# A change to a kernel

A Trainium2 kernel in raw Bass. Each change is traced through the code before it is run; then its result is given, and at the end why.

## The inputs

From the reference program:

~~~python
kernel_name = 'mk_dlrm_tower_d1_rec_r8_b2b877'
~~~

The reference program's inputs, by name, type and shape:

~~~text
dense_ctx: float32 [512, 16]
ids: int32 [512, 32]
tbl_0: float32 [125000, 16]
tbl_1: float32 [1250, 16]
tbl_2: float32 [125000, 16]
tbl_3: float32 [125000, 16]
tbl_4: float32 [1250, 16]
tbl_5: float32 [12500, 16]
tbl_6: float32 [1250, 16]
tbl_7: float32 [1000, 16]
tbl_8: float32 [12500, 16]
tbl_9: float32 [125000, 16]
tbl_10: float32 [1000, 16]
tbl_11: float32 [125000, 16]
tbl_12: float32 [12500, 16]
tbl_13: float32 [1000, 16]
tbl_14: float32 [1000, 16]
tbl_15: float32 [1000, 16]
tbl_16: float32 [1250, 16]
tbl_17: float32 [12500, 16]
tbl_18: float32 [125000, 16]
tbl_19: float32 [1250, 16]
tbl_20: float32 [125000, 16]
tbl_21: float32 [1000, 16]
tbl_22: float32 [1250, 16]
tbl_23: float32 [1000, 16]
tbl_24: float32 [1250, 16]
tbl_25: float32 [1250, 16]
tbl_26: float32 [1250, 16]
tbl_27: float32 [1250, 16]
tbl_28: float32 [12500, 16]
tbl_29: float32 [1000, 16]
tbl_30: float32 [1250, 16]
tbl_31: float32 [1000, 16]
W_top1: float32 [208, 512]
b_top1: float32 [512]
W_top2: float32 [512, 256]
b_top2: float32 [256]
W_top3: float32 [256, 1]
L0_rec_W0: float32 [32, 32, 64]
L0_rec_W1: float32 [32, 64, 64]
L0_rec_W2: float32 [32, 64, 64]
~~~

## The kernel

This version passes the check below.

~~~python
from contextlib import ExitStack
import numpy as np
import concourse.bass as bass
from concourse import mybir
F32 = mybir.dt.float32
I32 = mybir.dt.int32
ALU = mybir.AluOpType
ACT = mybir.ActivationFunctionType
AXIS = mybir.AxisListType
B, M, D, K = 512, 32, 16, 64
SAMPLES = [16, 24] + [32] * 6 + [24]
NP = len(SAMPLES)
START = [sum(SAMPLES[:_p]) for _p in range(NP + 1)]
C = max(SAMPLES) * D
GATHERS = [M * _n // 128 for _n in SAMPLES for _t in range(2)]
GATHERS_BEFORE = [sum(GATHERS[:_k]) for _k in range(2 * NP + 1)]
ROWS = 2 * M
DELTAS = 4
H = 32
H1, H2 = 512, 256
N1, N2 = H1 // 128, H2 // 128
EARLY = NP - 2
EARLY_COLUMNS, LATE = 2 * START[EARLY], 2 * (START[NP] - START[EARLY])
NV = 3
NZP = 3
R0_SLOTS, R1_SLOTS = 3, 3
GATHERED = 4
STAGES = [(0, 0)]
for _p in range(NP):
    STAGES.append((1, _p))
    if _p + 1 < NP:
        STAGES.append((0, _p + 1))
    if _p > 0:
        STAGES.append((2, _p - 1))
STAGES.append((2, NP - 1))
AHEAD = 2
LAYERS = [_stage for _stage in STAGES if _stage[0] > 0]
LAYERS[1:3] = [(2, 0), (1, 1)]
SELECTED = [_stage for _stage in LAYERS if _stage == (2, 0) or _stage[0] == 1 and _stage[1] < NP - 1]
BY_LOAD = [_stage for _stage in LAYERS if _stage not in SELECTED]
HALVES = 3
def pool_chunks(n, p):
    few = {(1, 0): 0, (1, 1): 0, (2, 0): 0, (2, 5): 4, (2, 6): 6, (2, 7): 6, (2, 8): 4}
    return few.get((n, p), 4 if n == 1 else 2)
def form_buffer(n, p):
    return 0 if n == 1 or p == NP - 1 else 1
def form_loads(n, p):
    return NP + 1 if (n, p) == (2, NP - 1) else p + 1
def at_once(n, p, k):
    return p > 0 and n > 0 and (n == 2 or k < 2)
def vector_units(n, p):
    if n == 0:
        return [(0, 0, 0, 4)]
    chunks = pool_chunks(n, p)
    units = [(0, 0, 0, 4), (0, 1, 0, 4), (1, 0, 0, 4 - max(0, chunks - 4))]
    if chunks < 4:
        units.append((1, 1, 0, 4 - chunks))
    return units
def pool_units(n, p):
    if n == 0:
        return []
    chunks = pool_chunks(n, p)
    first = 4 - min(4, chunks)
    units = [(1, s, s + 2) for s in range(first, 4, 2)]
    return units + [(0, s, s + 2) for s in range(4 - max(0, chunks - 4), 4, 2)]
VECTOR_AT, POOL_BEFORE, STAGE_AT = {}, {}, {}
_w = 0
for _k, _stage in enumerate(STAGES):
    if _stage == (1, 1):
        for _u in range(AHEAD):
            VECTOR_AT[2, 0, _u] = len(VECTOR_AT)
    for _u in range(AHEAD if _stage == (2, 0) else 0, len(vector_units(*_stage))):
        VECTOR_AT[(*_stage, _u)] = len(VECTOR_AT)
    POOL_BEFORE[_stage], STAGE_AT[_stage] = _w, _k
    _w += len(pool_units(*_stage))
def pool_after_q(stage, q):
    last = [k for k, unit in enumerate(pool_units(*stage)) if unit[0] == q]
    return POOL_BEFORE[stage] + last[-1] + 1 if last else None
def vector_after(stage):
    return VECTOR_AT[(*stage, len(vector_units(*stage)) - 1)] + 1
def pool_after(stage):
    return POOL_BEFORE[stage] + len(pool_units(*stage))
def build(nc, table, ids, base, w0, w0_mirror, not_twice, w12, select, dense, w_top1, b_top1, w_top2, b_top2, w_top3,
          out):
    x0_dram = nc.dram_tensor("x0_rows", (NP, 2, ROWS * C), F32).ap()
    with ExitStack() as ctx:
        def sb(name, shape, dt=F32):
            return ctx.enter_context(nc.sbuf_tensor(name, shape, dt))
        def sem(name):
            return ctx.enter_context(nc.semaphore(name))
        ids_all = sb("ids_all", [128, GATHERS_BEFORE[-1]], I32)
        table_base = sb("table_base", [128, GATHERS_BEFORE[-1]], I32)
        row_index = sb("row_index", [128, GATHERS_BEFORE[-1]], I32)
        gathered_rows = sb("gathered_rows", [128, GATHERED, max(GATHERS), D])
        h_form = sb("h_form", [128, 2, C])
        r0_forms = sb("r0_forms", [128, R0_SLOTS, 2, 4, C])
        r1_forms = sb("r1_forms", [128, R1_SLOTS, 2, 4, C])
        xj1_forms = [sb(f"xj1_forms{k}", [128, 2, C]) for k in range(2)]
        z_vector = sb("z_vector", [128, NV, 2, 4, C])
        z_pool = sb("z_pool", [128, NZP, 2, 2, C])
        z_square = sb("z_square", [128, 2, C])
        xj0_form = sb("xj0_form", [128, 2, C])
        w0_sb = sb("w0_sb", [128, 5, K])
        w0_extra = sb("w0_extra", [128, 4, K])
        fold_mask = sb("fold_mask", [128, 1])
        w12_sb = sb("w12_sb", [128, 2, 2, 8, K])
        select_sb = sb("select_sb", [128, 128])
        x_sb = [sb(f"x{n + 1}_sb", [128, C]) for n in range(3)]
        d_sums = sb("d_sums", [128, 3, B // 2])
        w_top1_sb = sb("w_top1_sb", [128, 2, H1])
        w_top2_sb = sb("w_top2_sb", [128, N1, H2])
        w_top3_sb = sb("w_top3_sb", [128, N2])
        b_top1_sb = sb("b_top1_sb", [128, N1])
        b_top2_sb = sb("b_top2_sb", [128, N2])
        spare = r0_forms[:, (NP - 3) % R0_SLOTS].rearrange("p t s c -> p (t s c)")
        spare_at = [0]
        def from_spare(columns):
            at = spare_at[0]
            spare_at[0] += columns
            return spare[:, at:at + columns]
        top_in = {pairs: from_spare(4 * (START[pairs[1]] - START[pairs[0]])).rearrange("p (f t c) -> p f t c", f=2, t=2)
                  for pairs in ((0, EARLY), (EARLY, NP))}
        hidden1 = from_spare(N1 * EARLY_COLUMNS).rearrange("p (k c) -> p k c", k=N1)
        hidden2 = from_spare(N2 * EARLY_COLUMNS).rearrange("p (k c) -> p k c", k=N2)
        late1 = from_spare(N1 * LATE).rearrange("p (k c) -> p k c", k=N1)
        late2 = from_spare(N2 * LATE).rearrange("p (k c) -> p k c", k=N2)
        xj0_last = z_square
        y_sb = h_form[0:1, 0].rearrange("o (t b) -> o t b", t=2)
        left = ctx.enter_context(nc.psum_tensor("left", [128, 2, 2, C], F32))
        result = [ctx.enter_context(nc.psum_tensor(f"result{n}", [128, C], F32)) for n in range(3)]
        y_psum = ctx.enter_context(nc.psum_tensor("y_psum", [128, B], F32))
        early_banks = [y_psum, result[0]]
        late1_psum = [left[:, 0, t, 0:2 * LATE].rearrange("p (k c) -> p k c", c=LATE) for t in range(2)]
        late2_psum = [left[:, 1, t] for t in range(2)]
        late3_psum = result[1]
        ids_loaded = sem("ids_loaded")
        w0_loaded = sem("w0_loaded")
        w12_loaded = sem("w12_loaded")
        select_loaded = sem("select_loaded")
        top_loaded = sem("top_loaded")
        w0_folded = sem("w0_folded")
        index_ready = sem("index_ready")
        rows_gathered = [[sem(f"rows_gathered_p{p}_t{t}") for t in range(2)] for p in range(NP)]
        xj0_loaded = [sem(f"xj0_loaded_t{t}") for t in range(2)]
        xj0_last_loaded = [sem(f"xj0_last_loaded_t{t}") for t in range(2)]
        left0_copied = sem("left0_copied")
        x0_stored = [[sem(f"x0_stored_p{p}_t{t}") for t in range(2)] for p in range(NP)]
        h_loaded = [sem(f"h_loaded_t{t}") for t in range(2)]
        r0_loaded = [[sem(f"r0_loaded_{k}_t{t}") for t in range(2)] for k in range(R0_SLOTS)]
        r1_loaded = [[sem(f"r1_loaded_{k}_t{t}") for t in range(2)] for k in range(R1_SLOTS)]
        xj1_loaded = [[sem(f"xj1_loaded{k}_t{t}") for t in range(2)] for k in range(2)]
        selected = sem("selected")
        left_copied = sem("left_copied")
        z_vector_ready = sem("z_vector_ready")
        z_vector_used = sem("z_vector_used")
        z_half_ready = sem("z_half_ready")
        z_pool_ready = sem("z_pool_ready")
        z_pool_used = sem("z_pool_used")
        z_square_ready = sem("z_square_ready")
        z_square_used = sem("z_square_used")
        x_ready = [sem(f"x{n + 1}_ready") for n in range(3)]
        x_summed = [sem(f"x{n + 1}_summed") for n in range(3)]
        early_in_ready = sem("early_in_ready")
        early_summed = sem("early_summed")
        early_ready = sem("early_ready")
        late_in_ready = sem("late_in_ready")
        late1_summed = sem("late1_summed")
        late2_summed = sem("late2_summed")
        late3_summed = sem("late3_summed")
        late1_by_scalar = sem("late1_by_scalar")
        late1_by_vector = sem("late1_by_vector")
        late2_by_scalar = sem("late2_by_scalar")
        late2_by_vector = sem("late2_by_vector")
        y_ready = sem("y_ready")
        y_stored = sem("y_stored")
        block = ctx.enter_context(nc.Block())
        def columns(p):
            return SAMPLES[p] * D
        def r_form(q, p, t):
            forms = r0_forms[:, p % R0_SLOTS, t] if q == 0 else r1_forms[:, p % R1_SLOTS, t]
            return forms.rearrange("p s c -> p (s c)")[:, 0:4 * columns(p)].rearrange("p (s c) -> p s c", s=4)
        def r_forms(q, p):
            forms = r0_forms[:, p % R0_SLOTS] if q == 0 else r1_forms[:, p % R1_SLOTS]
            return forms.rearrange("p t s c -> p t (s c)")[:, :, 0:4 * columns(p)].rearrange(
                "p t (s c) -> p t s c", s=4)
        def x0_rows(p, t):
            return x0_dram[p, t, 0:ROWS * columns(p)].rearrange("(r c) -> r c", r=ROWS)
        def result_of(n, p):
            return result[1] if (n, p) == (2, NP - 1) else result[n]
        def left_copies(stage, t):
            return 2 * STAGE_AT[stage] + t + 1
        @block.sync
        def _(sp):
            def store_x0(p, t):
                gathers = GATHERS[2 * p + t]
                sp.wait_ge(rows_gathered[p][t], 16 * gathers)
                for copy in range(2):
                    rows = x0_dram[p, t, M * copy * columns(p):M * (copy + 1) * columns(p)]
                    sp.dma_start(rows.rearrange("(g r d) -> r g d", r=128, d=D),
                                 gathered_rows[:, (2 * p + t) % GATHERED, 0:gathers]
                                 ).then_inc(x0_stored[p][t], 16)
            def load_h(p, t):
                sp.wait_ge(x0_stored[p][t], 32)
                if p > 0:
                    sp.wait_ge(left_copied, left_copies((0, p - 1), t))
                    sp.wait_ge(z_square_ready, 2 * (p - 1) + t + 1)
                sp.dma_start(h_form[:, t, 0:columns(p)],
                             x0_rows(p, t)[0:H].unsqueeze(1).broadcast_to([H, DELTAS, columns(p)])
                             ).then_inc(h_loaded[t], 16)
            def rotated(p, t, q):
                rows, width = x0_dram[p, t], columns(p)
                return bass.AP(tensor=rows.tensor, offset=rows.offset + (16 * q + 1) * width,
                               ap=[[width, H], [4 * width, DELTAS], [1, 4 * width]])
            def load_r0(p, t):
                if p >= R0_SLOTS:
                    sp.wait_ge(z_vector_ready, 2 * vector_after((2, p - R0_SLOTS)))
                    for n in (1, 2):
                        if pool_after_q((n, p - R0_SLOTS), 0):
                            sp.wait_ge(z_pool_ready, 2 * pool_after_q((n, p - R0_SLOTS), 0))
                sp.dma_start(r_form(0, p, t).rearrange("p s c -> p (s c)"), rotated(p, t, 0)
                             ).then_inc(r0_loaded[p % R0_SLOTS][t], 16)
            def load_r1(p, t):
                if p >= R1_SLOTS:
                    sp.wait_ge(z_vector_ready, 2 * vector_after((2, p - R1_SLOTS)))
                    sp.wait_ge(z_pool_ready, 2 * pool_after((2, p - R1_SLOTS)))
                sp.dma_start(r_form(1, p, t).rearrange("p s c -> p (s c)"), rotated(p, t, 1)
                             ).then_inc(r1_loaded[p % R1_SLOTS][t], 16)
            def load_top():
                sp.dma_start(w_top1_sb[:, 0], w_top1[0:128]).then_inc(top_loaded, 16)
                sp.dma_start(w_top1_sb[0:K + D, 1], w_top1[128:128 + K + D]).then_inc(top_loaded, 16)
                sp.dma_start(w_top2_sb[:], w_top2).then_inc(top_loaded, 16)
                sp.dma_start(w_top3_sb[:], w_top3).then_inc(top_loaded, 16)
                sp.dma_start(b_top1_sb[:], b_top1).then_inc(top_loaded, 16)
                sp.dma_start(b_top2_sb[:], b_top2).then_inc(top_loaded, 16)
            sp.dma_start(ids_all[:], ids).then_inc(ids_loaded, 16)
            for p in range(NP):
                store_x0(p, 0)
                load_h(p, 0)
                if p == 0:
                    load_r0(p, 0)
                store_x0(p, 1)
                if p > 0:
                    load_r0(p, 0)
                load_h(p, 1)
                load_r0(p, 1)
                for t in range(2):
                    load_r1(p, t)
                if p == 5:
                    load_top()
            for k, samples in enumerate((slice(0, START[EARLY]), slice(START[EARLY], B // 2))):
                sp.wait_ge(y_ready, k + 1)
                sp.dma_start(out.rearrange("(t b) o -> o t b", t=2)[:, :, samples], y_sb[:, :, samples]
                             ).then_inc(y_stored, 16)
            sp.wait_ge(y_stored, 32)
        @block.gpsimd
        def _(pool):
            rows = [(half, g) for half in range(2 * NP) for g in range(GATHERS[half])]
            def gather(first, end):
                for half, g in rows[first:end]:
                    p, t = divmod(half, 2)
                    if half >= GATHERED and g == 0:
                        before = divmod(half - GATHERED, 2)
                        pool.wait_ge(x0_stored[before[0]][before[1]], 32)
                    at = GATHERS_BEFORE[half] + g
                    nc.gpsimd.indirect_dma_start(
                        gathered_rows[:, half % GATHERED, g], None, table,
                        bass.IndirectOffsetOnAxis(ap=row_index[:, at:at + 1], axis=0)
                    ).then_inc(rows_gathered[p][t], 16)
            def products(n, p):
                for k, (q, s0, s1) in enumerate(pool_units(n, p)):
                    unit = POOL_BEFORE[n, p] + k
                    if k == 0:
                        for t in range(2):
                            pool.wait_ge(r1_loaded[p % R1_SLOTS][t], 16 * (p // R1_SLOTS + 1))
                            pool.wait_ge(r0_loaded[p % R0_SLOTS][t], 16 * (p // R0_SLOTS + 1))
                            pool.wait_ge(xj1_loaded[form_buffer(n, p)][t], 16 * form_loads(n, p))
                    if unit >= NZP:
                        pool.wait_ge(z_pool_used, unit - NZP + 1)
                    nc.gpsimd.tensor_tensor(
                        z_pool[:, unit % NZP, :, :, 0:columns(p)], r_forms(q, p)[:, :, s0:s1],
                        xj1_forms[form_buffer(n, p)][:, :, 0:columns(p)].unsqueeze(2).broadcast_to(
                            [128, 2, s1 - s0, columns(p)]), ALU.mult
                    ).then_inc(z_pool_ready, 2)
            pool.wait_ge(ids_loaded, 32)
            nc.gpsimd.tensor_tensor(row_index[:], ids_all[:], table_base[:], ALU.add).then_inc(index_ready, 1)
            pool.wait_ge(index_ready, 1)
            gather(0, GATHERS_BEFORE[4])
            for p, used in ((2, VECTOR_AT[1, 0, 1]), (3, VECTOR_AT[1, 1, 0])):
                pool.wait_ge(selected, SELECTED.index((1, p - 2)) + 1)
                for k in range(4):
                    gather(GATHERS_BEFORE[2 * p] + 4 * k, GATHERS_BEFORE[2 * p] + 4 * k + 4)
                    pool.wait_ge(z_vector_used, used + k)
            first = GATHERS_BEFORE[8]
            gather(first, first + 4)
            first += 4
            for n, p in STAGES:
                if pool_units(n, p):
                    products(n, p)
                    gathers = 4 if (n, p) == (1, 2) else 8
                    gather(first, first + gathers)
                    first += gathers
        @block.scalar
        def _(act):
            def left_free(stage, t):
                at = STAGE_AT[stage]
                if at > 0:
                    act.wait_ge(z_vector_ready, 2 * vector_after(STAGES[at - 1]) - 1 + t)
            def copy_h(p):
                for t in range(2):
                    act.wait_ge(h_loaded[t], 16 * (p + 1))
                    left_free((0, p), t)
                    h_rows = h_form[:, t, 0:columns(p)]
                    nc.scalar.activation(left[:, 1, t, 0:columns(p)], h_rows, ACT.Copy).then_inc(left_copied, 1)
                    if p > 0:
                        act.wait_ge(z_square_used, p)
                    nc.scalar.activation(z_square[:, t, 0:columns(p)], h_rows, ACT.Square).then_inc(z_square_ready, 1)
            def copy_xj1(n, p):
                for t in range(2):
                    act.wait_ge(xj1_loaded[form_buffer(n, p)][t], 16 * form_loads(n, p))
                    left_free((n, p), t)
                    nc.scalar.activation(left[:, 1, t, 0:columns(p)],
                                         xj1_forms[form_buffer(n, p)][:, t, 0:columns(p)], ACT.Copy
                                         ).then_inc(left_copied, 1)
            def relu(n, p):
                act.wait_ge(z_vector_used, vector_after((n, p)))
                if p > 0:
                    act.wait_ge(x_summed[n], p)
                    if n < 2:
                        if (n + 1, p - 1) in SELECTED:
                            act.wait_ge(selected, SELECTED.index((n + 1, p - 1)) + 1)
                        for t in range(2):
                            if n == 1 and p > 1:
                                act.wait_ge(xj0_loaded[t], 16 * (p - 1))
                            act.wait_ge(xj1_loaded[n][t], 16 * p)
                nc.scalar.activation(x_sb[n][:, 0:columns(p)], result_of(n, p)[:, 0:columns(p)], ACT.Relu
                                     ).then_inc(x_ready[n], 1)
            def sum_d(n, p, copied):
                act.wait_ge(x_ready[n], p + 1)
                for b in range(SAMPLES[p]):
                    rows = slice(D * b, D * b + D)
                    done = nc.scalar.activation(copied[:, rows], x_sb[n][:, rows], ACT.Copy,
                                                accum_out=d_sums[:, n, START[p] + b:START[p] + b + 1])
                done.then_inc(x_summed[n], 1)
            def load_xj1(n, p):
                act.wait_ge(x_ready[n - 1], p + 1)
                buffer = form_buffer(n, p)
                if form_loads(n, p) > 1:
                    before = (1, NP - 1) if (n, p) == (2, NP - 1) else (n, p - 1)
                    act.wait_ge(left_copied, left_copies(before, 1))
                    act.wait_ge(z_pool_ready, 2 * pool_after(before))
                for t in range(2):
                    rows = x_sb[n - 1][K * t + H:K * t + K, 0:columns(p)]
                    act.dma_start(xj1_forms[buffer][:, t, 0:columns(p)],
                                  rows.unsqueeze(1).broadcast_to([H, DELTAS, columns(p)])
                                  ).then_inc(xj1_loaded[buffer][t], 16)
            def load_xj0(n, p):
                act.wait_ge(x_ready[n - 1], p + 1)
                if n == 1:
                    act.wait_ge(z_square_used, NP)
                elif p > 1:
                    act.wait_ge(left0_copied, 2 * BY_LOAD.index((2, p - 1)) + 2)
                for t in range(2):
                    rows = x_sb[n - 1][K * t:K * t + H, 0:columns(p)]
                    home, loaded = (xj0_form, xj0_loaded) if n == 2 else (xj0_last, xj0_last_loaded)
                    act.dma_start(home[:, t, 0:columns(p)], rows.unsqueeze(1).broadcast_to([H, DELTAS, columns(p)])
                                  ).then_inc(loaded[t], 16)
            def copy_xj0(n, p):
                before = LAYERS[LAYERS.index((n, p)) - 1]
                for t in range(2):
                    if n == 2:
                        act.wait_ge(xj0_loaded[t], 16 * p)
                    else:
                        act.wait_ge(xj0_last_loaded[t], 16)
                    act.wait_ge(z_vector_ready, 2 * VECTOR_AT[(*before, 1)] + 1 + t)
                    home = xj0_form if n == 2 else xj0_last
                    nc.scalar.activation(left[:, 0, t, 0:columns(p)], home[:, t, 0:columns(p)], ACT.Copy
                                         ).then_inc(left0_copied, 1)
            def top_block(n, t, pairs, ready):
                samples = slice(START[pairs[0]], START[pairs[1]])
                nc.scalar.activation(top_in[pairs][K * (n % 2):K * (n % 2) + K, n // 2, t],
                                     d_sums[K * t:K * t + K, n, samples], ACT.Copy).then_inc(ready, 1)
            def y_out(pairs, bank):
                first, end = START[pairs[0]], START[pairs[1]]
                nc.scalar.activation(y_sb[:, :, first:end],
                                     bank[0:1, 0:2 * (end - first)].rearrange("o (t b) -> o t b", t=2),
                                     ACT.Copy).then_inc(y_ready, 1)
            def early_inputs():
                for n in range(3):
                    act.wait_ge(x_summed[n], EARLY)
                    for t in range(2):
                        top_block(n, t, (0, EARLY), early_in_ready)
            def early(k):
                act.wait_ge(early_summed, k + 1)
                bank = early_banks[k % 2]
                if k < N1:
                    nc.scalar.activation(hidden1[:, k], bank[:, 0:EARLY_COLUMNS], ACT.Relu,
                                         bias=b_top1_sb[:, k:k + 1]).then_inc(early_ready, 1)
                elif k < N1 + N2:
                    nc.scalar.activation(hidden2[:, k - N1], bank[:, 0:EARLY_COLUMNS], ACT.Relu,
                                         bias=b_top2_sb[:, k - N1:k - N1 + 1]).then_inc(early_ready, 1)
                else:
                    y_out((0, EARLY), bank)
            act.dma_start(table_base[:], base).then_inc(ids_loaded, 16)
            act.dma_start(w0_sb[:], w0).then_inc(w0_loaded, 16)
            act.dma_start(w0_extra[:], w0_mirror).then_inc(w0_loaded, 16)
            act.dma_start(fold_mask[:], not_twice).then_inc(w0_loaded, 16)
            act.dma_start(select_sb[:], select).then_inc(select_loaded, 16)
            act.dma_start(w12_sb[:], w12).then_inc(w12_loaded, 16)
            copy_h(0)
            relu(0, 0)
            load_xj1(1, 0)
            for p in range(NP - 1):
                if p < 2:
                    copy_xj1(1, p)
                if p > 1:
                    copy_xj0(2, p - 1)
                copy_h(p + 1)
                relu(1, p)
                if p > 0:
                    load_xj0(2, p)
                if p > 0:
                    copy_xj1(2, p - 1)
                relu(0, p + 1)
                if p + 1 == NP - 1:
                    load_xj0(1, p + 1)
                load_xj1(1, p + 1)
                if p + 1 == NP - 1:
                    copy_xj0(1, p + 1)
                if p > 1:
                    sum_d(2, p - 2, x_sb[2])
                if p > 0:
                    copy_xj1(1, p + 1)
                    if p + 1 < NP - 1:
                        if p > 1:
                            act.wait_ge(x_summed[2], p - 1)
                        sum_d(0, p + 1, x_sb[2])
                        act.wait_ge(x_summed[0], p + 2)
                    relu(2, p - 1)
                load_xj1(2, p)
            last = NP - 1
            copy_xj0(2, last - 1)
            act.wait_ge(z_vector_ready, 2 * vector_after((2, EARLY - 1)))
            act.wait_ge(z_pool_ready, 2 * pool_after((2, EARLY - 1)))
            for pairs in top_in:
                act.dma_start(top_in[pairs][K:K + D, 1], dense[:, :, START[pairs[0]]:START[pairs[1]]]
                              ).then_inc(top_loaded, 16)
            early_inputs()
            copy_xj1(2, last - 1)
            relu(1, last)
            load_xj0(2, last)
            load_xj1(2, last)
            act.wait_ge(top_loaded, 16 * 8)
            early(0)
            copy_xj0(2, last)
            for k in range(1, N1):
                early(k)
            copy_xj1(2, last)
            relu(2, last - 1)
            for n in range(2):
                act.wait_ge(x_summed[n], NP)
                for t in range(2):
                    top_block(n, t, (EARLY, NP), late_in_ready)
            for k in range(N1, N1 + N2):
                early(k)
            relu(2, last)
            act.wait_ge(x_summed[2], NP)
            top_block(2, 0, (EARLY, NP), late_in_ready)
            early(N1 + N2)
            act.wait_ge(late1_summed, 1)
            for k in range(N1 // 2):
                nc.scalar.activation(late1[:, k], late1_psum[0][:, k], ACT.Relu,
                                     bias=b_top1_sb[:, k:k + 1]).then_inc(late1_by_scalar, 1)
            act.wait_ge(late2_summed, 1)
            nc.scalar.activation(late2[:, 0], late2_psum[0][:, 0:LATE], ACT.Relu,
                                 bias=b_top2_sb[:, 0:1]).then_inc(late2_by_scalar, 1)
            act.wait_ge(late3_summed, 1)
            y_out((EARLY, NP), late3_psum)
        @block.vector
        def _(dve):
            def sum_d(n, p):
                dve.wait_ge(x_ready[n], p + 1)
                nc.vector.tensor_reduce(d_sums[:, n, START[p]:START[p + 1]],
                                        x_sb[n][:, 0:columns(p)].rearrange("p (b d) -> p b d", d=D),
                                        AXIS.X, ALU.add).then_inc(x_summed[n], 1)
            def products(n, p, k):
                j, q, s0, s1 = vector_units(n, p)[k]
                unit = VECTOR_AT[n, p, k]
                bank = 1 if n == 0 else j
                def inputs(t):
                    if n == 0:
                        dve.wait_ge(r0_loaded[p % R0_SLOTS][t], 16 * (p // R0_SLOTS + 1))
                    if n == 1 and k == 1:
                        dve.wait_ge(r1_loaded[p % R1_SLOTS][t], 16 * (p // R1_SLOTS + 1))
                    if bank == 1:
                        dve.wait_ge(left_copied, left_copies((n, p), t))
                    elif k == 0 and (n, p) in SELECTED:
                        dve.wait_ge(selected, SELECTED.index((n, p)) + 1)
                    elif k == 0:
                        dve.wait_ge(left0_copied, 2 * BY_LOAD.index((n, p)) + t + 1)
                if unit >= NV:
                    dve.wait_ge(z_vector_used, unit - NV + 1)
                if at_once(n, p, k):
                    for t in range(2):
                        inputs(t)
                    nc.vector.tensor_tensor(
                        z_vector[:, unit % NV, :, 0:s1 - s0, 0:columns(p)],
                        left[:, bank, :, 0:columns(p)].unsqueeze(2).broadcast_to([128, 2, s1 - s0, columns(p)]),
                        r_forms(q, p)[:, :, s0:s1], ALU.mult).then_inc(z_vector_ready, 2)
                    return
                def product(t, first, end):
                    return nc.vector.tensor_tensor(
                        z_vector[:, unit % NV, t, first - s0:end - s0, 0:columns(p)],
                        left[:, bank, t, 0:columns(p)].unsqueeze(1).broadcast_to([128, end - first, columns(p)]),
                        r_form(q, p, t)[:, first:end], ALU.mult)
                for t in range(2):
                    inputs(t)
                    if n == 0 and p < HALVES and t == 1:
                        product(t, s0, s0 + 2).then_inc(z_half_ready, 1)
                        product(t, s0 + 2, s1).then_inc(z_vector_ready, 1)
                    else:
                        product(t, s0, s1).then_inc(z_vector_ready, 1)
            dve.wait_ge(w0_loaded, 48)
            nc.vector.tensor_tensor(w0_sb[:, 0:3], w0_sb[:, 0:3], w0_extra[:, 0:3], ALU.add).then_inc(w0_folded, 1)
            nc.vector.scalar_tensor_tensor(w0_sb[:, 3], w0_extra[:, 3], fold_mask[:, 0:1], w0_sb[:, 3],
                                           ALU.mult, ALU.add).then_inc(w0_folded, 1)
            products(0, 0, 0)
            for p in range(NP):
                for k in range(len(vector_units(1, p))):
                    products(1, p, k)
                    if k == 1:
                        if p < 2 or p == NP - 1:
                            sum_d(0, p)
                        if p == 1:
                            sum_d(1, 0)
                        if p == NP - 1:
                            sum_d(2, p - 2)
                if p + 1 < NP:
                    products(0, p + 1, 0)
                if p == 0:
                    for k in range(AHEAD):
                        products(2, 0, k)
                else:
                    for k in range(AHEAD if p == 1 else 0, len(vector_units(2, p - 1))):
                        products(2, p - 1, k)
                        if k == (2 if p == 1 else 1):
                            sum_d(1, p)
            for k in range(len(vector_units(2, NP - 1))):
                products(2, NP - 1, k)
                if k == 1:
                    sum_d(2, NP - 2)
            sum_d(2, NP - 1)
            dve.wait_ge(x_summed[2], NP)
            nc.vector.tensor_copy(top_in[EARLY, NP][0:K, 1, 1],
                                  d_sums[K:2 * K, 2, START[EARLY]:START[NP]]).then_inc(late_in_ready, 1)
            dve.wait_ge(late1_summed, 2)
            for k in range(N1 // 2, N1):
                nc.vector.tensor_scalar(late1[:, k], late1_psum[1][:, k - N1 // 2], b_top1_sb[:, k:k + 1], 0.0,
                                        ALU.add, ALU.max).then_inc(late1_by_vector, 1)
            dve.wait_ge(late2_summed, 2)
            nc.vector.tensor_scalar(late2[:, 1], late2_psum[1][:, 0:LATE], b_top2_sb[:, 1:2], 0.0,
                                    ALU.add, ALU.max).then_inc(late2_by_vector, 1)
        @block.tensor
        def _(pe):
            def side_by_side(n, p, weights, z, first, last):
                for t in range(2):
                    done = nc.tensor.matmul(result_of(n, p)[K * t:K * t + K, 0:columns(p)], weights, z[:, t, 0:columns(p)],
                                            start=first, stop=last)
                return done
            def vector_unit(n, p, k, last=False):
                j, q, s0, s1 = vector_units(n, p)[k]
                unit = VECTOR_AT[n, p, k]
                pe.wait_ge(z_vector_ready, 2 * unit + 2)
                if k == 0 and (n, p) == (2, NP - 1):
                    pe.wait_ge(x_ready[1], NP)
                elif k == 0 and p > 0:
                    pe.wait_ge(x_ready[n], p)
                for s in range(s0, s1):
                    done = side_by_side(n, p, w12_sb[:, n - 1, j, 4 * q + s], z_vector[:, unit % NV, :, s - s0],
                                        k == 0 and s == s0, last and s == s1 - 1)
                done.then_inc(z_vector_used, 1)
            def layer0(p):
                unit = VECTOR_AT[0, p, 0]
                pe.wait_ge(z_square_ready, 2 * p + 2)
                if p > 0:
                    pe.wait_ge(x_ready[0], p)
                side_by_side(0, p, w0_sb[:, 4], z_square, True, False).then_inc(z_square_used, 1)
                if p < HALVES:
                    pe.wait_ge(z_vector_ready, 2 * unit + 1)
                    pe.wait_ge(z_half_ready, p + 1)
                for s in range(4):
                    if s == (2 if p < HALVES else 0):
                        pe.wait_ge(z_vector_ready, 2 * unit + 2)
                    done = side_by_side(0, p, w0_sb[:, s], z_vector[:, unit % NV, :, s], False, s == 3)
                done.then_inc(z_vector_used, 1)
            def pool_part(n, p):
                for k, (q, s0, s1) in enumerate(pool_units(n, p)):
                    unit = POOL_BEFORE[n, p] + k
                    pe.wait_ge(z_pool_ready, 2 * unit + 2)
                    for s in range(s0, s1):
                        done = side_by_side(n, p, w12_sb[:, n - 1, 1, 4 * q + s], z_pool[:, unit % NZP, :, s - s0],
                                            False, False)
                    done.then_inc(z_pool_used, 1)
            def select(n, p):
                pe.wait_ge(x_ready[n - 1], p + 1)
                at = LAYERS.index((n, p))
                if at > 0:
                    pe.wait_ge(z_vector_ready, 2 * (VECTOR_AT[(*LAYERS[at - 1], 1)] + 1))
                for t in range(2):
                    done = nc.tensor.matmul(left[:, 0, t, 0:columns(p)], select_sb[K * t:K * t + K],
                                            x_sb[n - 1][K * t:K * t + K, 0:columns(p)], start=True, stop=True)
                done.then_inc(selected, 1)
            def early(k):
                if k == 0:
                    pe.wait_ge(top_loaded, 16 * 8)
                    pe.wait_ge(early_in_ready, 6)
                if k == 1:
                    pe.wait_ge(x_ready[0], NP)
                if k >= 2:
                    pe.wait_ge(early_ready, k - 1)
                bank = early_banks[k % 2]
                if k < N1:
                    for half, rows in enumerate((128, K + D)):
                        done = nc.tensor.matmul(
                            bank[:, 0:EARLY_COLUMNS], w_top1_sb[0:rows, half, 128 * k:128 * k + 128],
                            top_in[0, EARLY][0:rows, half].rearrange("p t c -> p (t c)"), start=half == 0, stop=half == 1)
                elif k < N1 + N2:
                    pe.wait_ge(early_ready, N1)
                    for n in range(N1):
                        done = nc.tensor.matmul(
                            bank[:, 0:EARLY_COLUMNS], w_top2_sb[:, n, 128 * (k - N1):128 * (k - N1) + 128],
                            hidden1[:, n], start=n == 0, stop=n == N1 - 1)
                else:
                    pe.wait_ge(early_ready, N1 + N2)
                    for n in range(N2):
                        done = nc.tensor.matmul(bank[0:1, 0:EARLY_COLUMNS], w_top3_sb[:, n:n + 1],
                                                hidden2[:, n], start=n == 0, stop=n == N2 - 1)
                done.then_inc(early_summed, 1)
            def layer(n, p, after={}):
                units = len(vector_units(n, p))
                for k in range(units):
                    if k == 2:
                        pool_part(n, p)
                        for step in after.get("pool", ()):
                            step()
                    vector_unit(n, p, k, k == units - 1)
                    for step in after.get(k, ()):
                        step()
            def busy(count, bank=y_psum):
                for _ in range(count):
                    nc.tensor.matmul(bank[0:K, 0:4 * K], w0_sb[:, 0], w12_sb[:, 0, 0, 0:4], start=True, stop=True)
            pe.wait_ge(w0_loaded, 48)
            pe.wait_ge(w0_folded, 2)
            pe.wait_ge(w12_loaded, 16)
            pe.wait_ge(x0_stored[0][1], 32)
            busy(10)
            layer0(0)
            pe.wait_ge(select_loaded, 16)
            select(1, 0)
            busy(4)
            for p in range(NP - 1):
                layer(1, p)
                if p == 0:
                    select(2, 0)
                layer0(p + 1)
                if p == 0:
                    select(1, 1)
                    for k in range(AHEAD):
                        vector_unit(2, 0, k)
                elif p == 1:
                    vector_unit(2, 0, 2)
                    select(1, 2)
                    vector_unit(2, 0, 3, True)
                else:
                    layer(2, p - 1, {0: [lambda: select(1, p + 1)]} if (1, p + 1) in SELECTED else {})
            def late_top1(half):
                pe.wait_ge(late_in_ready, 4 if half == 0 else 6)
                rows = 128 if half == 0 else K + D
                for k in range(N1):
                    done = nc.tensor.matmul(
                        late1_psum[k // 2][:, k % 2], w_top1_sb[0:rows, half, 128 * k:128 * k + 128],
                        top_in[EARLY, NP][0:rows, half].rearrange("p t c -> p (t c)"), start=half == 0 and k % 2 == 0,
                        stop=half == 1 and k % 2 == 1)
                    if half == 1 and k % 2:
                        done.then_inc(late1_summed, 1)
            last = NP - 1
            layer(1, last)
            early(0)
            layer(2, last - 1, {0: [lambda: early(1)], 1: [lambda: early(2)],
                                "pool": [lambda: early(3)]})
            layer(2, last, {0: [lambda: early(N1)], 1: [lambda: early(N1 + 1)], "pool": [lambda: late_top1(0)]})
            early(N1 + N2)
            late_top1(1)
            for m in range(N2):
                for k in range(N1):
                    if k < N1 // 2:
                        pe.wait_ge(late1_by_scalar, k + 1)
                    else:
                        pe.wait_ge(late1_by_vector, k - N1 // 2 + 1)
                    done = nc.tensor.matmul(late2_psum[m][:, 0:LATE], w_top2_sb[:, k, 128 * m:128 * m + 128],
                                            late1[:, k], start=k == 0, stop=k == N1 - 1)
                done.then_inc(late2_summed, 1)
            pe.wait_ge(late2_by_scalar, 1)
            nc.tensor.matmul(late3_psum[0:1, 0:LATE], w_top3_sb[:, 0:1], late2[:, 0], start=True, stop=False)
            pe.wait_ge(late2_by_vector, 1)
            nc.tensor.matmul(late3_psum[0:1, 0:LATE], w_top3_sb[:, 1:2], late2[:, 1],
                             start=False, stop=True).then_inc(late3_summed, 1)
def kernel(**inputs):
    import concourse.bacc as bacc
    from concourse.bass_utils import run_bass_kernel_spmd
    a = {name: np.asarray(x) for name, x in inputs.items()}
    tables = [a[f"tbl_{m}"] for m in range(M)]
    starts = np.cumsum([0] + [t.shape[0] for t in tables[:-1]]).astype(np.int32)
    ids, base = [], []
    for p in range(NP):
        for t in range(2):
            first, gathers = B // 2 * t + START[p], GATHERS[2 * p + t]
            rows = a["ids"][first:first + SAMPLES[p]].T.reshape(gathers, 128)
            ids.append(rows.T)
            base.append(np.repeat(starts, SAMPLES[p]).reshape(gathers, 128).T)
    ids, base = np.concatenate(ids, axis=1), np.concatenate(base, axis=1)
    h, d = np.arange(128) // DELTAS, np.arange(128) % DELTAS
    q, s = np.arange(8) // 4, np.arange(8) % 4
    m = (h[:, None] + 16 * q + 4 * d[:, None] + s + 1) % M
    w0 = a["L0_rec_W0"]
    plain, mirror = w0[m[:, 0:4], h[:, None]], w0[h[:, None], m[:, 0:4]]
    squares = np.zeros((128, 1, K), w0.dtype)
    squares[0::DELTAS, 0] = w0[np.arange(M), np.arange(M)]
    not_twice = (d != DELTAS - 1).astype(np.float32).reshape(128, 1)
    w12 = np.stack([np.stack([w[m, H * j + h[:, None]] for j in range(2)], axis=1)
                    for w in (a["L0_rec_W1"], a["L0_rec_W2"])], axis=1)
    select = np.tile((np.arange(K)[:, None] == h).astype(np.float32), (2, 1))
    dense = a["dense_ctx"].reshape(2, B // 2, D).transpose(2, 0, 1)
    arrays = {
        "table": np.concatenate(tables, axis=0), "ids": ids, "base": base,
        "w0": np.concatenate([plain, squares], axis=1), "w0_mirror": mirror, "not_twice": not_twice,
        "w12": w12, "select": select, "dense": dense,
        "w_top1": a["W_top1"], "b_top1": a["b_top1"].reshape(N1, 128).T,
        "w_top2": a["W_top2"].reshape(N1, 128, H2).transpose(1, 0, 2),
        "b_top2": a["b_top2"].reshape(N2, 128).T,
        "w_top3": a["W_top3"].reshape(N2, 128).T,
    }
    arrays = {name: np.ascontiguousarray(x) for name, x in arrays.items()}
    nc = bacc.Bacc("TRN2", target_bir_lowering=False, num_devices=1, dynamic_dma_scratch_size=4096)
    ins = [nc.dram_tensor(name, x.shape, mybir.dt.from_np(x.dtype), kind="ExternalInput").ap()
           for name, x in arrays.items()]
    out = nc.dram_tensor("y", (B, 1), F32, kind="ExternalOutput").ap()
    build(nc, *ins, out)
    return run_bass_kernel_spmd(nc, [arrays], core_ids=[0]).results[0]["y"]
~~~

## The check

Each version is built for the chip and then run in the instruction-level simulator with its race detector on. The run must end, and the outputs must be finite and agree with the reference within bounds. A version can fail by a data race, a semaphore race, a deadlock, NaN or inf, wrong values, a read of memory that it has not written, or a refusal by the build. The simulator fills memory that was never written with NaN and refuses most reads of bytes that still belong to an earlier tile.

## Change 1, to the kernel above

~~~diff
--- before.py
+++ after.py
@@ -36,9 +36,10 @@
 AHEAD = 2
 LAYERS = [_stage for _stage in STAGES if _stage[0] > 0]
 LAYERS[1:3] = [(2, 0), (1, 1)]
-SELECTED = [_stage for _stage in LAYERS if _stage == (2, 0) or _stage[0] == 1 and _stage[1] < NP - 1]
+SELECTED = [_stage for _stage in LAYERS if _stage == (2, 0) or _stage[0] == 1 and _stage[1] < 3]
 BY_LOAD = [_stage for _stage in LAYERS if _stage not in SELECTED]
 HALVES = 3
+SUMMED = NP - 3
 def pool_chunks(n, p):
     few = {(1, 0): 0, (1, 1): 0, (2, 0): 0, (2, 5): 4, (2, 6): 6, (2, 7): 6, (2, 8): 4}
     return few.get((n, p), 4 if n == 1 else 2)
@@ -124,7 +125,6 @@
         hidden2 = from_spare(N2 * EARLY_COLUMNS).rearrange("p (k c) -> p k c", k=N2)
         late1 = from_spare(N1 * LATE).rearrange("p (k c) -> p k c", k=N1)
         late2 = from_spare(N2 * LATE).rearrange("p (k c) -> p k c", k=N2)
-        xj0_last = z_square
         y_sb = h_form[0:1, 0].rearrange("o (t b) -> o t b", t=2)
         left = ctx.enter_context(nc.psum_tensor("left", [128, 2, 2, C], F32))
         result = [ctx.enter_context(nc.psum_tensor(f"result{n}", [128, C], F32)) for n in range(3)]
@@ -142,7 +142,6 @@
         index_ready = sem("index_ready")
         rows_gathered = [[sem(f"rows_gathered_p{p}_t{t}") for t in range(2)] for p in range(NP)]
         xj0_loaded = [sem(f"xj0_loaded_t{t}") for t in range(2)]
-        xj0_last_loaded = [sem(f"xj0_last_loaded_t{t}") for t in range(2)]
         left0_copied = sem("left0_copied")
         x0_stored = [[sem(f"x0_stored_p{p}_t{t}") for t in range(2)] for p in range(NP)]
         h_loaded = [sem(f"h_loaded_t{t}") for t in range(2)]
@@ -329,18 +328,31 @@
                         if (n + 1, p - 1) in SELECTED:
                             act.wait_ge(selected, SELECTED.index((n + 1, p - 1)) + 1)
                         for t in range(2):
-                            if n == 1 and p > 1:
-                                act.wait_ge(xj0_loaded[t], 16 * (p - 1))
+                            if (n + 1, p - 1) in BY_LOAD:
+                                act.wait_ge(xj0_loaded[t], 16 * (BY_LOAD.index((n + 1, p - 1)) + 1))
                             act.wait_ge(xj1_loaded[n][t], 16 * p)
                 nc.scalar.activation(x_sb[n][:, 0:columns(p)], result_of(n, p)[:, 0:columns(p)], ACT.Relu
                                      ).then_inc(x_ready[n], 1)
-            def sum_d(n, p, copied):
-                act.wait_ge(x_ready[n], p + 1)
+            def sum_x1(p, part):
+                act.wait_ge(x_ready[0], p + 1)
+                if p > 2:
+                    act.wait_ge(x_summed[2], p - 2)
+                for b in range(SAMPLES[p] * part // 2, SAMPLES[p] * (part + 1) // 2):
+                    rows = slice(D * b, D * b + D)
+                    done = nc.scalar.activation(x_sb[2][:, rows], x_sb[0][:, rows], ACT.Copy,
+                                                accum_out=d_sums[:, 0, START[p] + b:START[p] + b + 1])
+                if part == 1:
+                    done.then_inc(x_summed[0], 1)
+            def relu_x3(p):
+                act.wait_ge(z_vector_used, vector_after((2, p)))
+                if p > 0:
+                    act.wait_ge(x_summed[2], p)
+                act.wait_ge(x_summed[0], p + 3)
                 for b in range(SAMPLES[p]):
                     rows = slice(D * b, D * b + D)
-                    done = nc.scalar.activation(copied[:, rows], x_sb[n][:, rows], ACT.Copy,
-                                                accum_out=d_sums[:, n, START[p] + b:START[p] + b + 1])
-                done.then_inc(x_summed[n], 1)
+                    done = nc.scalar.activation(x_sb[2][:, rows], result[2][:, rows], ACT.Relu,
+                                                accum_out=d_sums[:, 2, START[p] + b:START[p] + b + 1])
+                done.then_inc(x_summed[2], 1)
             def load_xj1(n, p):
                 act.wait_ge(x_ready[n - 1], p + 1)
                 buffer = form_buffer(n, p)
@@ -355,25 +367,20 @@
                                   ).then_inc(xj1_loaded[buffer][t], 16)
             def load_xj0(n, p):
                 act.wait_ge(x_ready[n - 1], p + 1)
-                if n == 1:
-                    act.wait_ge(z_square_used, NP)
-                elif p > 1:
-                    act.wait_ge(left0_copied, 2 * BY_LOAD.index((2, p - 1)) + 2)
+                load = BY_LOAD.index((n, p))
+                if load > 0:
+                    act.wait_ge(left0_copied, 2 * load)
                 for t in range(2):
                     rows = x_sb[n - 1][K * t:K * t + H, 0:columns(p)]
-                    home, loaded = (xj0_form, xj0_loaded) if n == 2 else (xj0_last, xj0_last_loaded)
-                    act.dma_start(home[:, t, 0:columns(p)], rows.unsqueeze(1).broadcast_to([H, DELTAS, columns(p)])
-                                  ).then_inc(loaded[t], 16)
+                    act.dma_start(xj0_form[:, t, 0:columns(p)],
+                                  rows.unsqueeze(1).broadcast_to([H, DELTAS, columns(p)])
+                                  ).then_inc(xj0_loaded[t], 16)
             def copy_xj0(n, p):
                 before = LAYERS[LAYERS.index((n, p)) - 1]
                 for t in range(2):
-                    if n == 2:
-                        act.wait_ge(xj0_loaded[t], 16 * p)
-                    else:
-                        act.wait_ge(xj0_last_loaded[t], 16)
+                    act.wait_ge(xj0_loaded[t], 16 * (BY_LOAD.index((n, p)) + 1))
                     act.wait_ge(z_vector_ready, 2 * VECTOR_AT[(*before, 1)] + 1 + t)
-                    home = xj0_form if n == 2 else xj0_last
-                    nc.scalar.activation(left[:, 0, t, 0:columns(p)], home[:, t, 0:columns(p)], ACT.Copy
+                    nc.scalar.activation(left[:, 0, t, 0:columns(p)], xj0_form[:, t, 0:columns(p)], ACT.Copy
                                          ).then_inc(left0_copied, 1)
             def top_block(n, t, pairs, ready):
                 samples = slice(START[pairs[0]], START[pairs[1]])
@@ -416,27 +423,28 @@
                     copy_xj0(2, p - 1)
                 copy_h(p + 1)
                 relu(1, p)
-                if p > 0:
+                if p > 0 and (1, p + 1) in SELECTED:
                     load_xj0(2, p)
                 if p > 0:
                     copy_xj1(2, p - 1)
                 relu(0, p + 1)
-                if p + 1 == NP - 1:
+                if (1, p + 1) in BY_LOAD:
                     load_xj0(1, p + 1)
                 load_xj1(1, p + 1)
-                if p + 1 == NP - 1:
+                if 2 <= p + 1 < NP - 1:
+                    sum_x1(p + 1, 0)
+                if (1, p + 1) in BY_LOAD:
                     copy_xj0(1, p + 1)
-                if p > 1:
-                    sum_d(2, p - 2, x_sb[2])
+                    load_xj0(2, p)
+                if 2 <= p + 1 < NP - 1:
+                    sum_x1(p + 1, 1)
+                load_xj1(2, p)
                 if p > 0:
                     copy_xj1(1, p + 1)
-                    if p + 1 < NP - 1:
-                        if p > 1:
-                            act.wait_ge(x_summed[2], p - 1)
-                        sum_d(0, p + 1, x_sb[2])
-                        act.wait_ge(x_summed[0], p + 2)
-                    relu(2, p - 1)
-                load_xj1(2, p)
+                    if p - 1 < SUMMED:
+                        relu_x3(p - 1)
+                    else:
+                        relu(2, p - 1)
             last = NP - 1
             copy_xj0(2, last - 1)
             act.wait_ge(z_vector_ready, 2 * vector_after((2, EARLY - 1)))
@@ -478,7 +486,7 @@
         @block.vector
         def _(dve):
             def sum_d(n, p):
-                dve.wait_ge(x_ready[n], p + 1)
+                dve.wait_ge(x_ready[n], p + 1 if n < 2 else p - SUMMED + 1)
                 nc.vector.tensor_reduce(d_sums[:, n, START[p]:START[p + 1]],
                                         x_sb[n][:, 0:columns(p)].rearrange("p (b d) -> p b d", d=D),
                                         AXIS.X, ALU.add).then_inc(x_summed[n], 1)
@@ -573,7 +581,12 @@
                 if k == 0 and (n, p) == (2, NP - 1):
                     pe.wait_ge(x_ready[1], NP)
                 elif k == 0 and p > 0:
-                    pe.wait_ge(x_ready[n], p)
+                    if n == 1:
+                        pe.wait_ge(x_ready[1], p)
+                    elif p <= SUMMED:
+                        pe.wait_ge(x_summed[2], p)
+                    else:
+                        pe.wait_ge(x_ready[2], p - SUMMED)
                 for s in range(s0, s1):
                     done = side_by_side(n, p, w12_sb[:, n - 1, j, 4 * q + s], z_vector[:, unit % NV, :, s - s0],
                                         k == 0 and s == s0, last and s == s1 - 1)
~~~

### Trace

1. Hunks in order.
   - SELECTED shrinks to layers (1,0), (2,0), (1,1), (1,2), and `SUMMED = 6` is added.
   - `xj0_last` and `xj0_last_loaded` go.
   - `relu` changes its xj0 wait.
   - `sum_d` on scalar becomes `sum_x1` in two parts (scratch output into x_sb[2]) and `relu_x3` (reads PSUM result[2], writes x_sb[2] and d_sums, increments x_summed[2] only).
   - `load_xj0`/`copy_xj0` use one buffer, xj0_form, indexed by BY_LOAD.
   - The scalar loop is reordered, and `load_xj1(2, p)` moves up.
   - Vector `sum_d` counts x_ready[2] from SUMMED.
   - PE waits on x_summed[2] for p <= 6, and on x_ready[2] at p = 7.

2. Lists. LAYERS is (1,0),(2,0),(1,1),(1,2),(2,1),(1,3),(2,2),(1,4),...,(2,6),(1,8),(2,7),(2,8). BY_LOAD is (2,1)=0, (1,3)=1, (2,2)=2, (1,4)=3, ..., (2,6)=10, (1,8)=11, (2,7)=12, (2,8)=13. PE issues select(1,0), select(2,0), select(1,1), and select(1,2) at p=1. From p=2 the guard `(1, p + 1) in SELECTED` is false. `selected` ends at 4 in SELECTED's order. Pool's waits resolve to 1 and 3, so both are met.

3. Does each load of xj0_form have a matching copy in order?
   - Scalar p=1: load(2,1).
   - p=2: copy(2,1), load(1,3) with left0_copied >= 2, copy(1,3), load(2,2) with >= 4.
   - p=3: copy(2,2), load(1,4) with >= 6, copy(1,4), load(2,3).
   - p=7: copy(2,6), load(1,8) with >= 22 after eleven copies, copy(1,8), load(2,7) with >= 24.
   - Tail: copy(2,7), load(2,8) with >= 26, copy(2,8).

   No load is missing or doubled; p=1 takes the early branch and later trips take the late one. Each load follows copies that themselves waited for 16*(index+1) on the previous DMA, so two DMAs never share xj0_loaded[t] in flight. That meets the one-in-flight warning in the Trainium skill's DMA page.

4. Is x_sb overwritten while those DMAs read it? relu(1,2) waits xj0_loaded >= 16 for (2,1). relu(1,3) waits 48 for (2,2), issued at p=2. relu(0,4) waits 32 for (1,3). relu(0,1), relu(1,1), relu(0,2) and relu(0,3) wait selected >= 1, 2, 3, 4. The xj1 reads keep `xj1_loaded[n][t], 16 * p`. Every reader is covered.

5. left bank 0 now takes ACT writes for (1,3) and later. copy_xj0(1,p+1) has `before` = (2,p-1) and waits for its unit 1. Those units and unit 1 of (1,p) are `at_once` with one +2 increment, so both t banks have been read. Vector reads (1,3) at k=0 after left0_copied >= 2*1+t+1. The only handover from PE to ACT is select(1,2), then copy_xj0(2,1), which waits for unit (1,2,1). Vector read that unit after selected >= 4.

6. Can copy_xj0(1,p+1) block for ever? It needs products(2,p-1,1). Vector must first do (1,p), (0,p+1) and (2,p-1,0). The last unit needs z_vector_used for three units back, the last of (1,p), which PE consumes without anything later from ACT. (0,p+1) needs copy_h(p+1), done earlier in the trip. Its r0 load waits for (2,p-2), which is older. (2,p-1,0) needs copy_xj0(2,p-1), done at the top. No cycle forms.

7. Moved `load_xj1(2, p)` waits for copy_xj1(2,p-1), earlier in the same trip, and for pool products(2,p-1). Pool's last unit there needs the unit three back used.
   - Normal trips: (2,p-1) has one unit, (1,p) has two, so three back is (2,p-2).
   - p=7: (2,6) has three units, so three back is the last of (1,7), consumed in layer(1,7) before any new copy.
   - p=1: the before-layer (2,0) has no pool units, so the wait is 0.

   Pool's intervening gather at p=3 reaches row 76, in half 10, and needs x0_stored[3][0]. SP has stored that after waits only on older stages. At p=6 the gather reaches 124, half 17, and needs x0_stored[6][1]. SP's earlier `load_r0(5, t)` and `load_r1(5, t)` wait for (2,2), older. This closes without a cycle.

8. x_sb[2] as scratch. sum_x1(2) has no prior writer. sum_x1(3) waits x_summed[2] >= 1, raised by relu_x3(0) at p=1. sum_x1(7) at p=6 waits for 5, from relu_x3(4). relu_x3(p) waits x_summed[0] >= p+3, which is sum_x1(p+2), issued in the same trip: p=0 needs 3, from vector sums 0 and 1 plus sum_x1(2). p=5 needs 8, from sum_x1(7). The halves 0..n/2 and n/2..n cover every sample, and part 1 alone increments. sum_d(0,8) stays on vector. relu(0,p+1) waits x_summed[0] >= p+1, so x_sb[0] is not overwritten early.

9. x_summed[2] and x_ready[2]. relu_x3 runs for 0..5, giving 6. relu(2,6) at p=7 waits for 6 and makes x_ready[2] = 1. Vector sum_d(2,6) waits 1, sum_d(2,7) waits 2, sum_d(2,8) waits 3. relu(2,7) and relu(2,8) wait x_summed 7 and 8. The final wait of NP=9 is met. The change of incrementing engine at 7 is ordered through x_ready[2], so there is no ambiguous count. early_inputs needs 7, which comes from vector at (1,8) k=1 with copy(1,8) and relu(2,6) already issued.

10. result[2]: does PE write before relu_x3's last slice is read? PE waits x_summed[2] >= p for p=1..6, then x_ready[2] >= 1 at p=7. (2,8) uses result[1]. Only the last activation increments, but the PSUM page states that ScalarE is strict FIFO, so it stands for the earlier slices. relu_x3 waits for vector_after((2,p)), which follows PE's pool part. The bank is not shared in time.

11. Legality and values. ScalarE may read fp32 PSUM. The activation page gives an accumulator of fp32 results, so Relu with accum_out sums the rectified values for 16 columns per sample. Removing xj0_last leaves z_square to copy_h alone, still held by z_square_used. left_copied increments still follow STAGES: (1,p), (0,p+1), (2,p-1), (1,p+1).

12. No fault was found. The riskiest new access is relu_x3's sliced PSUM read of result[2] against the next layer's first matmul, closed by `pe.wait_ge(x_summed[2], p)`. Next is the moved load_xj1 wait, closed by the pool slot count in step 7. The forecast is that the version passes.

Verdict before the run: it passes the check (chance of passing: 90 in 100).

### Result

The version passed the check. It also gave the right result on a Trainium2 chip.

## Why change 1 passed

A near version failed with a data race:

~~~text
RaceCondition: Single-core race (core 0)
WRITE(x3_sb) without proper synchronization with prior op READ(x3_sb) which is DVE instruction #105, but this WRITE is only synchronized with DVE instructions through #101.
Prior Instruction I-2144 : DVE TensorReduce wait:S[x3_ready]>=0 out=[dt.float32@d_sums_set+680:[[768, 128], [1, 32]]] in=[dt.float32@x3_sb_set:[[512, 128], [16, 32], [1, 16]]] op=AluOpType.add axis=AxisListType.X  update:S[x3_summed]++1
[cut]
~~~

From that version to this one:

~~~diff
--- before.py
+++ after.py
@@ -40,4 +40,5 @@
 BY_LOAD = [_stage for _stage in LAYERS if _stage not in SELECTED]
 HALVES = 3
+SUMMED = NP - 3
 def pool_chunks(n, p):
     few = {(1, 0): 0, (1, 1): 0, (2, 0): 0, (2, 5): 4, (2, 6): 6, (2, 7): 6, (2, 8): 4}
@@ -347,6 +348,5 @@
                 if p > 0:
                     act.wait_ge(x_summed[2], p)
-                if 2 <= p + 2 <= NP - 2:
-                    act.wait_ge(x_summed[0], p + 3)
+                act.wait_ge(x_summed[0], p + 3)
                 for b in range(SAMPLES[p]):
                     rows = slice(D * b, D * b + D)
@@ -442,5 +442,8 @@
                 if p > 0:
                     copy_xj1(1, p + 1)
-                    relu_x3(p - 1)
+                    if p - 1 < SUMMED:
+                        relu_x3(p - 1)
+                    else:
+                        relu(2, p - 1)
             last = NP - 1
             copy_xj0(2, last - 1)
@@ -484,5 +487,5 @@
         def _(dve):
             def sum_d(n, p):
-                dve.wait_ge(x_ready[n], p + 1 if n < 2 else p - EARLY + 1)
+                dve.wait_ge(x_ready[n], p + 1 if n < 2 else p - SUMMED + 1)
                 nc.vector.tensor_reduce(d_sums[:, n, START[p]:START[p + 1]],
                                         x_sb[n][:, 0:columns(p)].rearrange("p (b d) -> p b d", d=D),
@@ -579,5 +582,10 @@
                     pe.wait_ge(x_ready[1], NP)
                 elif k == 0 and p > 0:
-                    pe.wait_ge(x_ready[1] if n == 1 else x_summed[2], p)
+                    if n == 1:
+                        pe.wait_ge(x_ready[1], p)
+                    elif p <= SUMMED:
+                        pe.wait_ge(x_summed[2], p)
+                    else:
+                        pe.wait_ge(x_ready[2], p - SUMMED)
                 for s in range(s0, s1):
                     done = side_by_side(n, p, w12_sb[:, n - 1, j, 4 * q + s], z_vector[:, unit % NV, :, s - s0],
~~~

It holds because exactly one engine finishes each x3 pass. The easiest place to break is the handover at pass 6, where `sum_d(2, p - 2)` still runs on Vector at p=8.

`SUMMED = NP - 3` is 6, so ScalarE's `relu_x3` serves passes 0 to 5. `relu(2, 6)` writes `x_sb[2]` and raises `x_ready[2]` to 1. Vector's `sum_d(2, 6)` waits for `p - SUMMED + 1` = 1. `relu(2, 7)` waits for `x_summed[2]` at 7 before it overwrites.

The near version called `relu_x3(6)`, which does not increment `x_ready[2]`, and its wait used EARLY = 7: 6 - 7 + 1 = 0. The message prints `wait:S[x3_ready]>=0`. It also prints offset 680 = 2 × 256 + START[6] = 512 + 168, with 32 samples, so the read is pass 6's reduction. Nothing ordered it with the x3 write, which is likely an activation of `relu_x3(6)`; the message does not name the writer. Both engines would also have raised `x_summed[2]` for pass 6.

The rule comes from the message and the code: a wait for 0 orders nothing, and a buffer read on another engine needs a wait that its writer's increment, or a later one that covers the write, meets.

The trace in hindsight. The forecast was right. Step 9 decided it: `x_summed[2]` reaches 6, `relu(2,6)` makes `x_ready[2]` 1, and Vector waits 1, 2, 3. Recounted, this agrees with the code.

Step 7 is false in part: "Normal trips: (2,p-1) has one unit", with only p=7 and p=1 set apart. At p=6, (2,5) has 4 pool chunks, so two units. Three back from its last is the first unit of (1,6), consumed in `layer(1, 6)`. At p=2, the only unit of (2,1) is unit 2, below `NZP` = 3, so it waits for no slot, and (2,0) has no unit to be three back. The conclusion stands.

Step 12 ranked `result[2]` first, while the near run broke at `x_sb[2]`, which steps 8 and 9 had closed. The pass settles the deadlock doubts of steps 6 and 7 and the shared `xj0_form` of step 3 for this program, on the chip as well.

To carry over. When a reduction moves between engines for only some passes, evaluate each side's wait at the first pass after the switch. Check that it is above 0, that its producer increments that semaphore, and that only one engine reduces the pass.
